# A change to a kernel

A Trainium2 kernel in raw Bass. Each change is traced through the code before it is run; then its result is given, and at the end why.

## The inputs

From the reference program:

~~~python
kernel_name = 'mk_adj_resnorm_d4_adj_r2_419e8f'
~~~

The reference program's inputs, by name, type and shape:

~~~text
x: float32 [64, 128, 256]
adj: float32 [64, 128, 128]
nodemask: bool [64, 128]
L0_gnn_W_qkv: float32 [256, 1536]
L0_gnn_W_out: float32 [512, 256]
L0_gnn_b_out: float32 [256]
L1_gnn_W1: float32 [512, 256]
L1_gnn_b1: float32 [512]
L1_gnn_gamma: float32 [512]
L1_gnn_beta: float32 [512]
L1_gnn_W2: float32 [256, 512]
L1_gnn_b2: float32 [256]
L2_gnn_Wv: float32 [256, 256]
L2_gnn_bv: float32 [256]
L2_gnn_aw: float32 [512, 1]
L2_gnn_ab: float32 [1]
L2_gnn_Wk: float32 [3, 256, 256]
L2_gnn_bk: float32 [3, 256]
L3_gnn_W: float32 [256, 512]
~~~

## The kernel

This version passes the check below. Parts that the changes do not touch are left out, as marked.

~~~python
from contextlib import ExitStack
import concourse.bass as bass
from concourse import mybir
F32 = mybir.dt.float32
F32R = mybir.dt.float32r
BF16 = mybir.dt.bfloat16
U8 = mybir.dt.uint8
ALU = mybir.AluOpType
ACT = mybir.ActivationFunctionType
AX_X = mybir.AxisListType.X
AX_XY = mybir.AxisListType.XY
P = 128
HEADS = 8
DH = 64
MIX = 0.33
# ... lines 16 to 21 left out
def gnn_stack_kernel(nc, x, adj, nodemask, W_qkv, W_out, b_out, W1, b1, gamma, beta, W2, b2,
                     Wv, bv, aw, ab, Wk, bk, W3, out):
    NG, N, D = x.shape
    G = 2
    ITERS = NG // G
    DC = D // P
    INNER = HEADS * DH
    IC = INNER // P
    DHID = W1.shape[0]
# ... lines 31 to 37 stand in the diff
        free = nc.sbuf_bytes_remaining - 64
# ... lines 39 to 41 left out
        def at(name, shape, dt=F32, keep=True):
            size = 1
            for n in shape[1:]:
                size *= n
            size *= {F32: 4, F32R: 4, BF16: 2, U8: 1}[dt]
            t = nc.alloc_sbuf_tensor_at(name, shape, dt, offset=place[0])
            place[0] += (size + 31) // 32 * 32
            assert place[0] <= arena_base + free - 32, (name, place[0])
            return t
        def pair(name, shape):
# ... lines 52 to 58 stand in the diff
        wk01 = pair("wk01", [P, DC, 2, D])
        wk2 = pair("wk2", [P, DC, D + 2])
        w3t = pair("w3t", [P, DC, 2, D])
        bout_bc = at("bout_bc", [P, D])
        b1_bc = at("b1_bc", [P, DHID])
# ... lines 64 to 75 stand in the diff
        mrow_r = at("mrow_r", [P, G, P], BF16)
        xin = at("xin", [P, G, D])
        adj_in = at("adj_in", [P, G, P])
        mask_bc8 = at("mask_bc8", [P, G * P], U8)
# ... lines 80 to 86 stand in the diff
        DHn = at("DHn", [P, G, P])
        DHT = at("DHT", [P, G, P])
# ... lines 89 to 98 stand in the diff
        x1 = at("x1", [P, G, D])
# ... lines 100 to 111 left out
        alT = pair("alT", [P, G, P])
        yv = at("yv", [P, G, D])
# ... lines 114 to 120 stand in the diff
        degb = at("degb", [P, G])
        dcol = at("dcol", [P, G, 2])
        dpos = at("dpos", [P, G])
        dsafe = at("dsafe", [P, G])
# ... lines 125 to 132 stand in the diff
        NORM0, NORMH, NORM1, NORM2, NORM3 = range(5)
# ... lines 134 to 137 left out
        adjT = at("adjT", [P, G, P])
        xT0 = pair("xT0", [P, DC, G, P])
# ... lines 140 to 146 stand in the diff
        w3_raw = at("w3_raw", [P, DC, 2 * D])
# ... lines 148 to 152 left out
        bk_raw = at("bk_raw", [P, 3, D])
# ... lines 154 to 160 stand in the diff
        bprod = at("bprod", [P, 2, D])
        bsum = at("bsum", [P, 1])
        mask8 = at("mask8", [NG, P], U8)
        maskf = at("maskf", [NG, P])
        assert place[0] <= early_base
        PS = ctx.enter_context(nc.psum_tensor("PS", [P, 8, 512], F32))
        bA, bB, bD, bC, bE, bP, bQ, bR = range(8)
        def sem(name):
            return ctx.enter_context(nc.semaphore(name))
        ld_wqkv, ld_wout, ld_w1, ld_w2, ld_w3, ld_wk, ld_wv, ld_gate, ld_vec, ld_mask, ld_gb = (
            sem(n) for n in ("ld_wqkv", "ld_wout", "ld_w1", "ld_w2", "ld_w3", "ld_wk", "ld_wv", "ld_gate",
# ... lines 172 to 178 stand in the diff
        set_wji = sem("set_wji")
        set_pe = sem("set_pe")
        set_copy = sem("set_copy")
        set_hi = sem("set_hi")
        set_lo = sem("set_lo")
# ... lines 184 to 200 stand in the diff
         act_u, act_aT, act_x1, act_al) = (
            sem("act_" + n) for n in ("ax", "relu", "hT", "xT2", "Z01", "Z2", "E", "Y", "xT3", "za", "zb", "u",
# ... lines 203 to 206 left out
            sem("dve_" + n) for n in ("ax", "hb", "mvh", "hT", "mv1", "xT2", "Z2", "sj", "al", "Y", "Yl", "o2",
                                      "mv2", "xT3", "zb", "o3", "mv3", "hn", "x2", "x3",
                                      "alw"))
        (pool_resid1, pool_rsh, pool_rs1, pool_rs2, pool_aT, pool_z0, pool_Yl, pool_out) = (
            sem("pool_" + n) for n in ("resid1", "rsh", "rs1", "rs2", "aT", "z0", "Yl", "out"))
# ... lines 212 to 214 left out
        class Steps:
            def __init__(self, eng, counter, i, per_group):
                self.eng, self.counter, self.i, self.per_group, self.n = eng, counter, i, per_group, 0
            def count(self, ins):
                self.n += 1
                ins.then_inc(self.counter, 1)
                return self.n
            def wait(self, n):
                self.eng.wait_ge(self.counter, self.i * self.per_group + n)
            def done(self, ins):
                self.wait(self.count(ins))
        raw = wqkv_raw
        splits = []
        for c in range(DC):
# ... lines 229 to 237 stand in the diff
        for c in range(DC):
# ... lines 239 to 256 stand in the diff
        og = out.rearrange("g n d -> n g d")
        mask_rows = nodemask.rearrange("(i g) n -> i (g n)", g=G)
        def set_up_done(eng):
            eng.wait_ge(set_hi, N_SPLITS)
            eng.wait_ge(set_lo, N_SPLITS - (FIRST_DERIVED - FIRST_FROM_SBUF))
# ... lines 262 to 268 stand in the diff
            eng.sem_inc(dve_past if eng is nc.vector else pool_past, 1)
        block = ctx.enter_context(nc.Block())
        @block.sync
        def _(sp):
# ... lines 273 to 290 left out
            def used(i):
                sp.wait_ge(pe_adjT, i + 1)
                sp.wait_ge(pe_xT0, i + 1)
# ... lines 294 to 301 stand in the diff
            used(0)
# ... lines 303 to 311 left out
        def _(pe):
            def mm3(dst, lhs, rhs, start=True, stop=True):
                pe.matmul(dst, lhs[0], rhs[0], start=start, stop=False)
                pe.matmul(dst, lhs[0], rhs[1], start=False, stop=False)
                return pe.matmul(dst, lhs[1], rhs[0], start=False, stop=stop)
            def both(t, *index):
                return t[0][index], t[1][index]
# ... lines 319 to 330 stand in the diff
                        last = pe.transpose(PS[:, bQ + k // 2, (k % 2) * D + c * P:(k % 2) * D + (c + 1) * P],
                                            w2_raw[:, c, k * P:(k + 1) * P], ident[:])
                last.then_inc(set_pe, 1)
# ... lines 334 to 339 left out
                for c in range(DC):
                    for t in range(2):
                        for o in range(DC):
# ... lines 343 to 358 stand in the diff
                                     start=(k == 0), stop=(k == HC - 1))
                last.then_inc(set_pe, 1)
                pe.wait_ge(set_maskf, 1)
                pe.transpose(PS[:, bB, 0:NG], maskf[:], ident[0:NG, 0:NG]).then_inc(set_pe, 1)
            def adjT_(i, j):
# ... lines 364 to 366 left out
                for g in range(G):
                    last = pe.transpose(PS[:, bA, g * P:(g + 1) * P], adj_in[:, g, :], ident[:])
# ... lines 369 to 375 stand in the diff
                                            xin[:, g, c * P:(c + 1) * P], ident[:])
                last.then_inc(pe_xT0, 1)
            def qk_(i, k):
                bank = (bC, bD)[k % 2]
# ... lines 380 to 386 stand in the diff
                    pe.wait_ge(act_qk, i * 4 + k - 1)
                for m in range(2 * k, 2 * k + 2):
                    t, h = m // 4, 2 * (m % 4)
                    for c in range(DC):
                        last = mm3(PS[:, bank, (m % 2) * G * P:(m % 2 + 1) * G * P],
                                   both(wqk, A, c, t, slice(h, h + 2)), both(xT0, A, c),
                                   start=(c == 0), stop=(c == DC - 1))
                last.then_inc(pe_qk, 1)
            def D_(i):
# ... lines 396 to 398 left out
                pe.wait_ge(dve_wone, i + 1)
                for g in range(G):
# ... lines 401 to 416 stand in the diff
                    last = pe.transpose(PS[:, bA, g * P:(g + 1) * P], DHn[:, g, :], ident[:])
                last.then_inc(pe_DHT, 1)
            def AT_(i):
                pe.wait_ge(act_DHT, i + 1)
                pe.wait_ge(pool_BHT, i * G + G)
                for g in range(G):
                    last = pe.matmul(PS[:, bA, g * P:(g + 1) * P], BHT[:, g, :], DHT[:, g, :], start=True, stop=True)
                last.then_inc(pe_AT, 1)
# ... lines 425 to 433 stand in the diff
                    pe.matmul(PS[:, banks[par], :], mrow_l[p:p + DH, t, :],
                              mrow_r[p:p + DH, t:t + 1, :].to_broadcast([DH, HEADS // 2, P]),
                              start=True, stop=False, skip_group_check=True)
                for k in range(HEADS // 2):
                    for par in range(2):
                        p = par * DH
                        last = pe.matmul(PS[:, banks[par], k * P:(k + 1) * P], qk[p:p + DH, k, t, :],
                                         qk[p:p + DH, QKB // 2 + k, t, :], start=False,
# ... lines 442 to 479 stand in the diff
                pe.wait_ge(dve_x1, j * G + g + 1)
                pe.wait_ge(act_AT, j + 1)
# ... lines 482 to 564 left out
            def group(i, j, n):
                F, B, L = i is not None, j is not None, n is not None
                if F:
# ... lines 568 to 621 stand in the diff
                    W_(i, 1)
# ... lines 623 to 650 left out
        def _(act):
# ... lines 652 to 655 left out
            copy = ACT.Copy
            def set_up():
                def move(dst, src, n):
                    act.wait_ge(set_pe, n)
# ... lines 660 to 666 stand in the diff
                        adjT_(0)
# ... lines 668 to 671 left out
                    if factor is None:
                        act.activation(hi, src, copy).then_inc(set_hi, 1)
                    else:
# ... lines 675 to 681 stand in the diff
                act.activation(adjT[:].rearrange("p g n -> p (g n)"), PS[:, bA, 0:G * P], copy).then_inc(act_adjT, 1)
            def xT0_(i):
# ... lines 684 to 692 stand in the diff
                act.wait_ge(pool_gate, i)
# ... lines 694 to 703 stand in the diff
                act.activation(adjTb[:], adjT[:], copy).then_inc(act_adjTb, 1)
# ... lines 705 to 719 stand in the diff
            def AT_(i):
# ... lines 721 to 735 stand in the diff
            def x1_(j, g):
                act.wait_ge(dve_x1, j * G + g + 1)
# ... lines 738 to 784 left out
            def group(i, j, n):
# ... lines 786 to 791 left out
                if F:
                    qk_(i, 2)
# ... lines 794 to 824 stand in the diff
                    al_(j, 0)
                    Z2_(j, 1)
# ... lines 827 to 840 stand in the diff
# ... lines 841 to 865 left out
        def _(dve):
# ... lines 867 to 878 stand in the diff
                    dve.wait_ge(set_prod, 2)
                    dve.tensor_reduce(wji[:], prod[:], AX_X, ALU.add).then_inc(set_wji, 1)
# ... lines 881 to 899 left out
            def low_part(lo, src, hi, hi_ready, value, done):
                dve.wait_ge(hi_ready, value)
                dve.tensor_tensor(lo, src, f32(hi), ALU.subtract).then_inc(done, 1)
# ... lines 903 to 912 left out
            def front(i):
                step = Steps(dve, dve_fstep, i, DVE_FSTEPS)
                counted = {}
                def xT0_():
                    low_part(xT0[1][:].rearrange("p c g n -> p (c g n)"), PS[:, bE, :],
                             xT0[0][:].rearrange("p c g n -> p (c g n)"), act_xT0, i + 1, dve_xT0)
                def incidence():
# ... lines 920 to 926 stand in the diff
                    step.done(dve.tensor_scalar(cnt[:], cnt[:], 1.0, None, ALU.max))
                    dve.reciprocal(Be[:], cnt[:]).then_inc(dve_Be, 1)
                    dve.wait_ge(a_in, i * 16 + 16)
                    dve.tensor_reduce(degf[:], adj_in[:], AX_X, ALU.add).then_inc(dve_deg, 1)
                def Dn_():
# ... lines 932 to 939 left out
                    dve.tensor_tensor(rA[:], Dn[:], dcol[:, :, 1], ALU.mult).then_inc(dve_Dn, 1)
# ... lines 941 to 974 stand in the diff
                    dve.wait_ge(pool_resid0, i + 1)
                    dve.tensor_tensor(ys0[:, t], PS[:, (bB, bD)[t], 0:D], ys0[:, t], ALU.add).then_inc(dve_y0, 1)
                def bn0_(t):
                    dve.wait_ge(dve_y0, i * G + t + 1)
                    counted[t] = step.count(dve.bn_stats(st[:, NORM0, t], ys0[:, t]))
                def mv0_(t):
# ... lines 981 to 987 stand in the diff
# ... lines 988 to 1076 left out
# ... lines 1077 to 1083 stand in the diff
# ... lines 1084 to 1087 left out
                if B:
# ... lines 1089 to 1092 left out
# ... lines 1093 to 1121 stand in the diff
# ... lines 1122 to 1124 left out
# ... lines 1125 to 1156 stand in the diff
# ... lines 1157 to 1200 left out
        def _(pool):
            def set_up():
# ... lines 1203 to 1206 left out
# ... lines 1207 to 1213 stand in the diff
                pool.memset(gate_c[:, 1:2], 0.0).then_inc(pool_const, 1)
                pool.memset(mhalf[:], -0.5).then_inc(pool_const, 1)
                pool.memset(eps_c[:], LN_EPS).then_inc(pool_const, 1)
                pool.memset(mask_ab[:], 0.0).then_inc(pool_const, 1)
# ... lines 1218 to 1232 stand in the diff
                    pool.tensor_tensor(prod[:, t], wv2_raw[:], aw_bc[:, t:t + 1, :].to_broadcast([P, DC, D]), ALU.mult)\
# ... lines 1234 to 1248 left out
            def front(i):
                step = Steps(pool, pool_fstep, i, POOL_FSTEPS)
                def operator():
                    pool.wait_ge(dve_Be, i + 1)
                    settle(pool)
                    for g in range(G):
                        pool.tensor_scalar(BHT[:, g], HT[:, g], Be[:, g:g + 1], None, ALU.mult)\
                            .then_inc(pool_BHT, 1)
                def resid_():
                    pool.wait_ge(x_in, i * 16 + 16)
                    pool.tensor_tensor(ys0[:], xin[:], bout_bc[:].unsqueeze(1).to_broadcast([P, G, D]), ALU.add)\
# ... lines 1260 to 1275 stand in the diff
# ... lines 1276 to 1302 left out
                return step, resid_, rsh_, rs1_, rs2_, out_, aT_, z0_, Yl_
# ... lines 1304 to 1310 stand in the diff
# ... lines 1311 to 1317 left out
                if B:
# ... lines 1319 to 1325 stand in the diff
# ... lines 1326 to 1350 left out
def kernel(**inputs):
# ... lines 1352 to 1357 left out
    for name in _INS:
# ... lines 1359 to 1362 left out
        args.append(nc.dram_tensor(f"in_{name}_dram", a.shape, _mybir.dt.from_np(a.dtype), kind="ExternalInput").ap())
    shape = tuple(inputs["x"].shape)
    args.append(nc.dram_tensor("out_0_dram", shape, _mybir.dt.float32, kind="ExternalOutput").ap())
# ... lines 1366 to 1368 left out
~~~

## The check

Each version is built for the chip and then run in the instruction-level simulator with its race detector on. The run must end, and the outputs must be finite and agree with the reference within bounds. A version can fail by a data race, a semaphore race, a deadlock, NaN or inf, wrong values, a read of memory that it has not written, or a refusal by the build. The simulator fills memory that was never written with NaN and refuses most reads of bytes that still belong to an earlier tile.

## Change 1, to the kernel above

~~~diff
--- before.py
+++ after.py
@@ -31,7 +31,6 @@
     HC = DHID // P
     QKB = 2 * INNER // P
     SCALE = float(DH) ** -0.5
-    VX = DH + 1
     assert N == P and D == 256 and DHID == 512 and INNER == 512 and QKB == 8
     ctx = ExitStack()
     with ctx:
@@ -52,7 +51,7 @@
             return at(name + "_hi", shape, F32R), at(name + "_lo", shape, F32R)
         ident = at("ident", [P, P])
         wqk = pair("wqk", [P, DC, 2, HEADS, DH])
-        wvo = pair("wvo", [P, DC, INNER + D])
+        wv = pair("wv", [P, DC, INNER])
         wout = pair("wout", [P, IC, D])
         w1t = pair("w1t", [P, DC, DHID])
         w2t = pair("w2t", [P, HC, D])
@@ -64,12 +63,12 @@
         b2_bc = at("b2_bc", [P, D])
         bk_bc = at("bk_bc", [P, D])
         bw_bc = at("bw_bc", [P, D])
-        mask33 = at("mask33", [P, NG])
+        mask_c = at("mask_c", [P, NG])
         gate_c = at("gate_c", [P, 2])
         mask_ab = at("mask_ab", [P, 4])
         mhalf = at("mhalf", [P, 1])
         eps_c = at("eps_c", [P, 1])
-        vext = at("vext", [P, G, HEADS, VX])
+        vh = at("vh", [P, G, HEADS, DH])
         z2 = pair("z2", [P, G, D + 2])
         wone = at("wone", [P, G, 2])
         mrow_l = at("mrow_l", [P, G, P], BF16)
@@ -80,7 +79,6 @@
         work_base = place[0]
         adjTb = at("adjTb", [P, G, P])
         gate = at("gate", [P, G, P])
-        gT = pair("gT", [P, G, P])
         aT = pair("aT", [P, G, P])
         HT = at("HT", [P, G, P])
         BHT = at("BHT", [P, G, P])
@@ -89,10 +87,8 @@
         AT = at("AT", [P, G, P])
         mbc = at("mbc", [P, G * P])
         xT2 = pair("xT2", [P, DC, G, P])
-        vo = pair("vo", [P, G, D])
         prob = at("prob", [P, 2, HEADS, P])
         probT = at("probT", [P, HEADS, P])
-        osb = at("osb", [P, HEADS, DH])
         oT = pair("oT", [P, G, IC, P])
         ys0 = at("ys0", [P, G, D])
         ysb = at("ysb", [P, G, D])
@@ -114,7 +110,7 @@
         yT = pair("yT", [P, G, D])
         za = at("za", [P, G, D])
         zb = pair("zb", [P, G, D])
-        m33 = at("m33", [P, G])
+        mcol = at("mcol", [P, G])
         cnt = at("cnt", [P, G])
         Be = at("Be", [P, G])
         degf = at("degf", [P, G])
@@ -125,8 +121,9 @@
         drec = at("drec", [P, G])
         Dn = at("Dn", [P, G])
         rA = at("rA", [P, G])
-        m8 = at("m8", [P, G, HEADS])
-        rl = at("rl", [P, G, 2, HEADS // 2])
+        neg_max = at("neg_max", [P, G, HEADS])
+        row_sum = at("row_sum", [P, G, HEADS])
+        rl = at("rl", [P, G, HEADS])
         sji = at("sji", [P, G, 3])
         den = at("den", [P, G])
         rden = at("rden", [P, G])
@@ -140,7 +137,6 @@
         qk = at("qk", [P, QKB, G, P])
         place[0] = work_base
         wqkv_raw = at("wqkv_raw", [P, DC, HEADS, 3, DH])
-        wv_flat = at("wv_flat", [P, DC, INNER])
         wout_raw = at("wout_raw", [P, IC, D])
         w1_raw = at("w1_raw", [P, HC, D])
         w2_raw = at("w2_raw", [P, DC, DHID])
@@ -154,7 +150,6 @@
         gamma_c = at("gamma_c", [P, HC])
         beta_c = at("beta_c", [P, HC])
         beta_bc = at("beta_bc", [P, HC, P])
-        wvT = at("wvT", [P, IC, D])
         w2T_raw = at("w2T_raw", [P, HC, D])
         prod = at("prod", [P, 2, DC, D])
         wji = at("wji", [P, 2, DC])
@@ -172,7 +167,6 @@
                              "ld_vec", "ld_mask", "ld_gb"))
         ident_ok = sem("ident_ok")
         pool_const = sem("pool_const")
-        set_flat = sem("set_flat")
         set_maskf = sem("set_maskf")
         set_beta = sem("set_beta")
         set_prod = sem("set_prod")
@@ -184,17 +178,17 @@
         set_pool_lo = sem("set_pool_lo")
         set_small = sem("set_small")
         x_in, a_in, m_in, y_out = (sem(n) for n in ("x_in", "a_in", "m_in", "y_out"))
-        (pe_adjT, pe_xT0, pe_qk, pe_D, pe_v, pe_vo, pe_DHT, pe_AT, pe_S, pe_PT, pe_PV, pe_OT, pe_y0) = (
-            sem("pe_" + n) for n in ("adjT", "xT0", "qk", "D", "v", "vo", "DHT", "AT", "S", "PT", "PV", "OT", "y0"))
-        (act_adjT, act_xT0, act_gate, act_qk, act_v, act_vo, act_DHT, act_AT, act_exp, act_PT, act_OT,
-         act_gT, act_adjTb, act_mrow, act_mbc) = (
-            sem("act_" + n) for n in ("adjT", "xT0", "gate", "qk", "v", "vo", "DHT", "AT", "exp", "PT", "OT",
-                                        "gT", "adjTb", "mrow", "mbc"))
-        (dve_xT0, dve_HT, dve_wone, dve_m33, dve_Be, dve_Dn, dve_DH, dve_vo, dve_sub, dve_O, dve_OT, dve_y0, dve_mv0,
-         dve_deg, dve_x1) = (sem("dve_" + n) for n in ("xT0", "HT", "wone", "m33", "Be", "Dn", "DH", "vo", "sub", "O", "OT", "y0",
-                                                "mv0", "deg", "x1"))
-        (pool_resid0, pool_BHT, pool_gate, pool_gT, pool_rs0) = (
-            sem("pool_" + n) for n in ("resid0", "BHT", "gate", "gT", "rs0"))
+        (pe_adjT, pe_xT0, pe_qk, pe_D, pe_v, pe_DHT, pe_AT, pe_S, pe_PT, pe_OT, pe_y0) = (
+            sem("pe_" + n) for n in ("adjT", "xT0", "qk", "D", "v", "DHT", "AT", "S", "PT", "OT", "y0"))
+        (act_adjT, act_xT0, act_gate, act_qk, act_v, act_DHT, act_AT, act_exp, act_PT, act_OT,
+         act_adjTb, act_mrow, act_mbc) = (
+            sem("act_" + n) for n in ("adjT", "xT0", "gate", "qk", "v", "DHT", "AT", "exp", "PT", "OT",
+                                        "adjTb", "mrow", "mbc"))
+        (dve_xT0, dve_HT, dve_wone, dve_mcol, dve_Be, dve_Dn, dve_DH, dve_max, dve_attn, dve_OT, dve_y0, dve_mv0,
+         dve_deg, dve_x1) = (sem("dve_" + n) for n in ("xT0", "HT", "wone", "mcol", "Be", "Dn", "DH", "max", "attn", "OT",
+                                                       "y0", "mv0", "deg", "x1"))
+        (pool_resid0, pool_BHT, pool_gate, pool_rs0) = (
+            sem("pool_" + n) for n in ("resid0", "BHT", "gate", "rs0"))
         (pe_ax, pe_h, pe_hT, pe_y1, pe_xT2, pe_Z01, pe_Z2, pe_si, pe_T1, pe_T2, pe_xT3, pe_Z3, pe_T3) = (
             sem("pe_" + n) for n in ("ax", "h", "hT", "y1", "xT2", "Z01", "Z2", "si", "T1", "T2", "xT3", "Z3", "T3"))
         (act_ax, act_relu, act_hT, act_xT2, act_Z01, act_Z2, act_E, act_Y, act_xT3, act_za, act_zb,
@@ -229,9 +223,9 @@
             splits.append((raw[:, c, :, 0:2, :].rearrange("p h t d -> p t h d"), wqk[0][:, c], wqk[1][:, c], None,
                            (ld_wqkv, 16)))
         for c in range(DC):
-            splits.append((raw[:, c, :, 2, :], wvo[0][:, c, 0:INNER].rearrange("p (h d) -> p h d", h=HEADS),
-                           wvo[1][:, c, 0:INNER].rearrange("p (h d) -> p h d", h=HEADS), None, (ld_wqkv, 16)))
-        SET_WVT, SET_W2T, SET_W1, SET_W3, SET_WVO, SET_BW, SET_MASK = 1, 2, 3, 4, 5, 6, 7
+            splits.append((raw[:, c, :, 2, :], wv[0][:, c].rearrange("p (h d) -> p h d", h=HEADS),
+                           wv[1][:, c].rearrange("p (h d) -> p h d", h=HEADS), None, (ld_wqkv, 16)))
+        SET_W2T, SET_W1, SET_W3, SET_BW, SET_MASK = 1, 2, 3, 4, 5
         FIRST_FROM_PSUM = len(splits)
         for c in range(DC):
             splits.append((PS[:, 2 + c, :], w1t[0][:, c], w1t[1][:, c], None, (set_pe, SET_W1)))
@@ -239,18 +233,16 @@
             splits.append((PS[:, 4 + c, :].rearrange("p (t o) -> p t o", t=2), w3t[0][:, c], w3t[1][:, c], None,
                            (set_pe, SET_W3)))
         FIRST_FROM_SBUF = len(splits)
-        splits.append((wout_raw[:], wout[0][:], wout[1][:], None, (ld_wout, 16)))
         for k in range(2):
             splits.append((wk_raw[:, k], wk01[0][:, :, k, :], wk01[1][:, :, k, :], None, (ld_wk, 48)))
         splits.append((wk_raw[:, 2], wk2[0][:, :, 0:D], wk2[1][:, :, 0:D], None, (ld_wk, 48)))
         FIRST_DERIVED = len(splits)
-        splits.append((PS[:, bQ, :].rearrange("p (c d) -> p c d", c=DC), wvo[0][:, :, INNER:], wvo[1][:, :, INNER:],
-                       None, (set_pe, SET_WVO)))
+        splits.append((wout_raw[:], wout[0][:], wout[1][:], MIX, (ld_wout, 16)))
         for k in range(HC):
-            splits.append((w2T_raw[:, k], w2t[0][:, k], w2t[1][:, k], gamma_c[:, k:k + 1], (set_copy, 2)))
+            splits.append((w2T_raw[:, k], w2t[0][:, k], w2t[1][:, k], gamma_c[:, k:k + 1], (set_copy, 1)))
         splits.append((wji[:].rearrange("p t c -> p c t"), wk2[0][:, :, D:], wk2[1][:, :, D:], None, (set_wji, 1)))
         N_SPLITS = len(splits)
-        N_COPIES = 4
+        N_COPIES = 3
         N_SMALL = 3
         xg = x.rearrange("g n d -> n g d")
         ag = adj.rearrange("g n m -> n g m")
@@ -262,7 +254,7 @@
             eng.wait_ge(set_pool_lo, FIRST_DERIVED - FIRST_FROM_SBUF)
             eng.wait_ge(set_copy, N_COPIES)
             eng.wait_ge(set_small, N_SMALL)
-            eng.wait_ge(pool_const, 12)
+            eng.wait_ge(pool_const, 11)
             eng.wait_ge(ld_vec, 16 * 3)
         dve_past, pool_past = sem("dve_past"), sem("pool_past")
         def settle(eng):
@@ -294,8 +286,10 @@
                 sp.wait_ge(dve_deg, i + 1)
                 sp.wait_ge(dve_DH, i * G + G)
                 sp.wait_ge(pool_resid0, i + 1)
-                sp.wait_ge(act_mbc, i + 1)
+                sp.wait_ge(act_mbc, i * G + G)
                 sp.wait_ge(act_mrow, i * 2 + 2)
+                sp.wait_ge(act_gate, i + 1)
+                sp.wait_ge(pool_gate, i + 1)
             def store_group(j):
                 sp.wait_ge(pool_out, j * G + G)
                 sp.dma_start(og[:, bass.ds(j * G, G), :], xout[:]).then_inc(y_out, 16)
@@ -319,12 +313,6 @@
             A = slice(None)
             def set_up():
                 pe.wait_ge(ident_ok, 2)
-                pe.wait_ge(set_flat, 1)
-                for k in range(IC):
-                    for c in range(DC):
-                        last = pe.transpose(PS[:, bA + k // 2, (k % 2) * D + c * P:(k % 2) * D + (c + 1) * P],
-                                            wv_flat[:, c, k * P:(k + 1) * P], ident[:])
-                last.then_inc(set_pe, 1)
                 pe.wait_ge(ld_w2, 16)
                 for k in range(HC):
                     for c in range(DC):
@@ -343,16 +331,10 @@
                             last = pe.transpose(PS[:, 4 + c, t * D + o * P:t * D + (o + 1) * P],
                                                 w3_raw[:, o, t * D + c * P:t * D + (c + 1) * P], ident[:])
                 last.then_inc(set_pe, 1)
-                pe.wait_ge(set_copy, 2)
+                pe.wait_ge(set_copy, 1)
                 pe.wait_ge(set_hi, FIRST_FROM_SBUF)
                 pe.wait_ge(set_lo, FIRST_FROM_SBUF)
                 group(None, None, 0)
-                pe.wait_ge(ld_wout, 16)
-                for c in range(DC):
-                    for k in range(IC):
-                        last = pe.matmul(PS[:, bQ, c * D:(c + 1) * D], wvT[:, k, c * P:(c + 1) * P], wout_raw[:, k, :],
-                                         start=(k == 0), stop=(k == IC - 1))
-                last.then_inc(set_pe, 1)
                 pe.wait_ge(set_beta, 1)
                 for k in range(HC):
                     last = pe.matmul(PS[:, bR, 0:D], beta_bc[:, k, :], w2T_raw[:, k, :],
@@ -369,7 +351,8 @@
                 last.then_inc(pe_adjT, 1)
             def xT0_(i):
                 pe.wait_ge(x_in, i * 16 + 16)
-                pe.wait_ge(dve_O, i * G)
+                pe.wait_ge(act_OT, i * G)
+                pe.wait_ge(dve_OT, i * G)
                 for c in range(DC):
                     for g in range(G):
                         last = pe.transpose(PS[:, bE, (c * G + g) * P:(c * G + g + 1) * P],
@@ -380,7 +363,8 @@
                 if k == 0:
                     pe.wait_ge(act_xT0, i + 1)
                     pe.wait_ge(dve_xT0, i + 1)
-                    pe.wait_ge(dve_O, i * G)
+                    pe.wait_ge(act_OT, i * G)
+                    pe.wait_ge(dve_OT, i * G)
                 if k == 1:
                     pe.wait_ge(dve_y0, i * G)
                 if k >= 2:
@@ -401,16 +385,10 @@
                     last = pe.matmul(PS[:, bA, 2 * g:2 * g + 2], HT[:, g, :], wone[:, g, :], start=True, stop=True)
                 last.then_inc(pe_D, 1)
             def v_(i, g):
-                bv_, bo_ = ((bB, bD), (bE, bC))[g]
                 for c in range(DC):
-                    last = mm3(PS[:, bv_, :], both(xT0, A, c, g), both(wvo, A, c, slice(0, INNER)),
+                    last = mm3(PS[:, (bB, bE)[g], :], both(xT0, A, c, g), both(wv, A, c),
                                start=(c == 0), stop=(c == DC - 1))
                 last.then_inc(pe_v, 1)
-                pe.wait_ge(act_qk, i * 4 + 4)
-                for c in range(DC):
-                    last = mm3(PS[:, bo_, 0:D], both(xT0, A, c, g), both(wvo, A, c, slice(INNER, INNER + D)),
-                               start=(c == 0), stop=(c == DC - 1))
-                last.then_inc(pe_vo, 1)
             def DHT_(i):
                 pe.wait_ge(dve_DH, i * G + G)
                 for g in range(G):
@@ -425,9 +403,8 @@
             def S_(i, t):
                 if t == 0:
                     pe.wait_ge(act_mrow, i * 2 + 2)
+                    pe.wait_ge(act_qk, i * 4 + 4)
                 pe.wait_ge(act_v, i * G + t + 1)
-                pe.wait_ge(act_vo, i * G + t + 1)
-                pe.wait_ge(dve_vo, i * G + t + 1)
                 banks = ((bB, bD), (bC, bE))[t]
                 for par in range(2):
                     p = par * DH
@@ -442,38 +419,33 @@
                                          stop=(k == HEADS // 2 - 1), skip_group_check=True)
                 last.then_inc(pe_S, 1)
             def PT_(i, t):
-                pe.wait_ge(act_exp, i * G + t + 1)
+                pe.wait_ge(dve_attn, i * G + t + 1)
+                if t == 1:
+                    pe.wait_ge(act_PT, i * G + 1)
                 for h in range(HEADS):
                     last = pe.transpose(PS[:, (bB, bD)[h // 4], (h % 4) * P:(h % 4 + 1) * P], prob[:, t, h, :],
                                         ident[:])
                 last.then_inc(pe_PT, 1)
-            def PV_(i, t, half):
+            def PV_(i, t):
                 if t == 0:
-                    pe.wait_ge(dve_sub, i * G + G)
+                    pe.wait_ge(act_exp, i * 2 * G + 2 * G)
                     pe.wait_ge(act_v, i * G + G)
                 pe.wait_ge(act_PT, i * G + t + 1)
-                for slot in range(half * HEADS // 2, (half + 1) * HEADS // 2):
-                    h = 2 * (slot % 4) + slot // 4
-                    last = pe.matmul(PS[:, (bC, bE)[h // 4], (h % 4) * VX:(h % 4 + 1) * VX], probT[:, slot, :],
-                                     vext[:, t, h, :], start=True, stop=True)
-                if half == 1:
-                    last.then_inc(pe_PV, 1)
-            def OT_(i, t, j):
-                pe.wait_ge(dve_O, i * G + t + 1)
-                if t == 0 and j is not None:
-                    pe.wait_ge(act_E, j * 2 * G + 2 * G)
-                for k in range(IC):
-                    last = pe.transpose(PS[:, bP, k * P:(k + 1) * P], osb[:, 2 * k:2 * k + 2, :], ident[:])
+                for k in range(HEADS // 2):
+                    for par in range(2):
+                        last = pe.matmul(PS[par * DH:(par + 1) * DH, (bC, bE)[t], k * P:(k + 1) * P],
+                                         vh[:, t, 2 * k + par, :], probT[:, par * (HEADS // 2) + k, :],
+                                         start=True, stop=True)
                 last.then_inc(pe_OT, 1)
             def W_(i, t):
                 pe.wait_ge(act_OT, i * G + t + 1)
                 pe.wait_ge(dve_OT, i * G + t + 1)
                 if t == 0:
-                    pe.wait_ge(pool_gT, i + 1)
-                dst = PS[:, (bB, bD)[t], 0:D]
+                    pe.wait_ge(act_PT, i * G + G)
                 for k in range(IC):
-                    mm3(dst, both(oT, A, t, k), both(wout, A, k), start=(k == 0), stop=False)
-                mm3(dst, both(gT, A, t), both(vo, A, t), start=False, stop=True).then_inc(pe_y0, 1)
+                    last = mm3(PS[:, (bB, bD)[t], 0:D], both(oT, A, t, k), both(wout, A, k),
+                               start=(k == 0), stop=(k == IC - 1))
+                last.then_inc(pe_y0, 1)
             def ax_(j, g, n):
                 if g == 1 and n is not None:
                     pe.wait_ge(act_adjT, n + 1)
@@ -568,54 +540,49 @@
                     qk_(i, 2)
                 if B:
                     h_(j, 0)
+                if F:
+                    qk_(i, 3)
+                if B:
                     h_(j, 1)
                 if F:
-                    qk_(i, 3)
                     D_(i)
                     v_(i, 0)
+                    v_(i, 1)
+                    S_(i, 0)
+                    DHT_(i)
                 if B:
                     hT_(j, 0)
+                if F:
+                    S_(i, 1)
+                if B:
                     hT_(j, 1)
                 if F:
-                    DHT_(i)
-                    v_(i, 1)
+                    AT_(i)
                 if B:
                     y1_(j, 0)
                     y1_(j, 1)
                 if F:
-                    AT_(i)
-                    S_(i, 0)
+                    PT_(i, 0)
                 if B:
                     xT2_(j)
-                if F:
-                    S_(i, 1)
-                if B:
                     Z_(j, 0, i)
                 if F:
-                    PT_(i, 0)
+                    PT_(i, 1)
+                    PV_(i, 0)
                 if B:
                     Z_(j, 1, i)
                     si_(j, 0)
-                if F:
-                    PV_(i, 0, 0)
-                if B:
                     si_(j, 1)
                 if F:
-                    PV_(i, 0, 1)
-                    PT_(i, 1)
+                    PV_(i, 1)
                 if B:
                     T1_(j, 0)
                     T1_(j, 1)
                 if F:
-                    OT_(i, 0, j)
-                    PV_(i, 1, 0)
-                    PV_(i, 1, 1)
+                    W_(i, 0)
                 if B:
                     T2_(j, 0)
                     T2_(j, 1)
-                if F:
-                    OT_(i, 1, j)
-                    W_(i, 0)
                 if L:
                     xT0_(n)
                 if F:
@@ -660,7 +627,6 @@
                     act.activation(dst, src, copy).then_inc(set_copy, 1)
                 for n, (src, hi, lo, factor, (ready, value)) in enumerate(splits):
                     if n == FIRST_FROM_PSUM:
-                        move(wvT[:].rearrange("p (b k) d -> p b (k d)", b=2), PS[:, bA:bA + 2, :], SET_WVT)
                         move(w2T_raw[:].rearrange("p (b k) d -> p b (k d)", b=2), PS[:, bQ:bQ + 2, :], SET_W2T)
                     if n == FIRST_FROM_SBUF:
                         xT0_(0)
@@ -675,7 +641,7 @@
                         act.wait_ge(ld_gb, 32)
                         act.activation(hi, src, copy, scale=factor).then_inc(set_hi, 1)
                 move(bw_bc[:], PS[:, bR, 0:D], SET_BW)
-                move(mask33[:], PS[:, bB, 0:NG], SET_MASK)
+                move(mask_c[:], PS[:, bB, 0:NG], SET_MASK)
             def adjT_(i):
                 act.wait_ge(pe_adjT, i + 1)
                 act.wait_ge(act_adjTb, i)
@@ -684,9 +650,9 @@
                 act.wait_ge(pe_xT0, i + 1)
                 act.activation(xT0[0][:].rearrange("p c g n -> p (c g n)"), PS[:, bE, :], copy).then_inc(act_xT0, 1)
             def gate_(i):
-                act.wait_ge(act_adjT, i + 1)
-                act.wait_ge(pool_gT, i)
-                act.activation(gate[:], adjT[:], ACT.Exp, scale=-1.0).then_inc(act_gate, 1)
+                act.wait_ge(a_in, i * 16 + 16)
+                act.wait_ge(dve_attn, i * G)
+                act.activation(gate[:], adj_in[:], ACT.Exp, scale=-1.0).then_inc(act_gate, 1)
             def mask_(i):
                 act.wait_ge(m_in, i * 16 + 16)
                 act.wait_ge(pe_S, i * G)
@@ -694,10 +660,10 @@
                 for dst, a in ((mrow_l, 0), (mrow_r, 2)):
                     act.activation(dst[:].rearrange("p g n -> p (g n)"), mask_bc8[:], ACT.Identity,
                                    bias=mask_ab[:, a + 1:a + 2], scale=mask_ab[:, a:a + 1]).then_inc(act_mrow, 1)
-                act.activation(mbc[:], mask_bc8[:], copy).then_inc(act_mbc, 1)
-            def gT_(i):
-                act.wait_ge(pool_gate, i + 1)
-                act.activation(gT[0][:], gate[:], copy).then_inc(act_gT, 1)
+                act.wait_ge(dve_mcol, i + 1)
+                for g in range(G):
+                    act.activation(mbc[:, g * P:(g + 1) * P], mask_bc8[:, g * P:(g + 1) * P], copy,
+                                   scale=mcol[:, g:g + 1]).then_inc(act_mbc, 1)
             def carry(i):
                 act.wait_ge(dve_al, i * G)
                 act.wait_ge(pool_aT, i)
@@ -705,15 +671,11 @@
             def qk_(i, k):
                 act.wait_ge(pe_qk, i * 4 + k + 1)
                 act.activation(qk[:, 2 * k:2 * k + 2].rearrange("p m g n -> p (m g n)"),
-                               PS[:, (bC, bD)[k % 2], :], copy).then_inc(act_qk, 1)
+                               PS[:, (bC, bD)[k % 2], :], copy, scale=SCALE if k < 2 else 1.0).then_inc(act_qk, 1)
             def v_(i, g):
-                bv_, bo_ = ((bB, bD), (bE, bC))[g]
                 act.wait_ge(pe_v, i * G + g + 1)
-                act.activation(vext[:, g, :, 0:DH], PS[:, bv_, :].rearrange("p (h d) -> p h d", h=HEADS), copy)\
+                act.activation(vh[:, g], PS[:, (bB, bE)[g], :].rearrange("p (h d) -> p h d", h=HEADS), copy)\
                     .then_inc(act_v, 1)
-                act.wait_ge(pe_vo, i * G + g + 1)
-                act.wait_ge(dve_m33, i + 1)
-                act.activation(vo[0][:, g, :], PS[:, bo_, 0:D], copy, scale=m33[:, g:g + 1]).then_inc(act_vo, 1)
             def DHT_(i):
                 act.wait_ge(pe_DHT, i + 1)
                 act.activation(DHT[:].rearrange("p g n -> p (g n)"), PS[:, bA, 0:G * P], copy).then_inc(act_DHT, 1)
@@ -721,15 +683,22 @@
                 act.wait_ge(pe_AT, i + 1)
                 act.activation(AT[:].rearrange("p g n -> p (g n)"), PS[:, bA, 0:G * P], copy).then_inc(act_AT, 1)
             def exp_(i, t):
-                act.wait_ge(dve_sub, i * G + t + 1)
-                act.activation(prob[:, t], prob[:, t], ACT.Exp, scale=SCALE).then_inc(act_exp, 1)
+                act.wait_ge(dve_max, i * G + t + 1)
+                for h in range(HEADS):
+                    bank = ((bB, bD), (bC, bE))[t][h // (HEADS // 2)]
+                    k = h % (HEADS // 2)
+                    last = act.activation(prob[:, t, h, :], PS[:, bank, k * P:(k + 1) * P], ACT.Exp,
+                                          bias=neg_max[:, t, h:h + 1], accum_out=row_sum[:, t, h:h + 1])
+                    if k == HEADS // 2 - 1:
+                        last.then_inc(act_exp, 1)
             def PT_(i, t):
                 act.wait_ge(pe_PT, i * G + t + 1)
+                act.wait_ge(pe_OT, i * G + t)
                 act.activation(probT[:].rearrange("p (b k) n -> p b (k n)", b=2), PS[:, bB:bD + 1, :], copy)\
                     .then_inc(act_PT, 1)
             def OT_(i, t):
                 act.wait_ge(pe_OT, i * G + t + 1)
-                act.activation(oT[0][:, t].rearrange("p k n -> p (k n)"), PS[:, bP, :], copy).then_inc(act_OT, 1)
+                act.activation(oT[0][:, t].rearrange("p k n -> p (k n)"), PS[:, (bC, bE)[t], :], copy).then_inc(act_OT, 1)
             def u_(j, g):
                 act.wait_ge(dve_Dn, j + 1)
                 act.activation(resid[:, g], bw_bc[:], copy, scale=rA[:, g:g + 1]).then_inc(act_u, 1)
@@ -794,31 +763,34 @@
                     mask_(i)
                 if B:
                     relu_(j, 0)
+                if F:
+                    qk_(i, 3)
+                if B:
                     relu_(j, 1)
                 if F:
-                    qk_(i, 3)
                     v_(i, 0)
+                    v_(i, 1)
                 if B:
                     aT_(j)
                     hT_(j, 0)
                 if F:
                     DHT_(i)
+                    exp_(i, 0)
                 if B:
                     hT_(j, 1)
                 if F:
-                    v_(i, 1)
+                    exp_(i, 1)
                     AT_(i)
-                    gT_(i)
                 if B:
                     xT2_(j)
                 if F:
-                    exp_(i, 0)
+                    PT_(i, 0)
                 if B:
                     Z01_(j, 0)
                     Z2_(j, 0)
                 if F:
-                    PT_(i, 0)
-                    exp_(i, 1)
+                    PT_(i, 1)
+                    OT_(i, 0)
                 if B:
                     E_(j, 0)
                     E_(j, 1)
@@ -827,14 +799,12 @@
                     al_(j, 1)
                     Z01_(j, 1)
                 if F:
-                    PT_(i, 1)
-                    OT_(i, 0)
+                    OT_(i, 1)
                 if B:
                     Y_(j, 0)
                     Y_(j, 1)
                 if F:
                     carry(i)
-                    OT_(i, 1)
                 if L:
                     xT0_(n)
                     adjT_(n)
@@ -867,12 +837,9 @@
             def f32(t):
                 return t.bitcast(F32)
             def set_up():
-                dve.wait_ge(ld_wqkv, 16)
-                dve.tensor_copy(wv_flat[:].rearrange("p c (h d) -> p c h d", h=HEADS), wqkv_raw[:, :, :, 2, :])\
-                    .then_inc(set_flat, 1)
                 def rows():
                     dve.wait_ge(ld_mask, 16)
-                    dve.tensor_scalar(maskf[:], mask8[:], MIX, None, ALU.mult).then_inc(set_maskf, 1)
+                    dve.tensor_scalar(maskf[:], mask8[:], 1.0, None, ALU.mult).then_inc(set_maskf, 1)
                     dve.wait_ge(ld_gb, 32)
                     dve.tensor_copy(beta_bc[:], beta_c[:].unsqueeze(2).to_broadcast([P, HC, P])).then_inc(set_beta, 1)
                 def gate_vectors():
@@ -920,7 +887,7 @@
                     dve.wait_ge(act_adjT, i + 1)
                     dve.tensor_scalar(HT[:], adjT[:], 0.0, None, ALU.not_equal).then_inc(dve_HT, 1)
                     dve.tensor_copy(wone[:, :, 0:1], adjT[:, :, 0:1]).then_inc(dve_wone, 1)
-                    dve.tensor_copy(m33[:], mask33[:, bass.ds(i * G, G)]).then_inc(dve_m33, 1)
+                    dve.tensor_copy(mcol[:], mask_c[:, bass.ds(i * G, G)]).then_inc(dve_mcol, 1)
                 def counts():
                     dve.wait_ge(dve_HT, i + 1)
                     step.done(dve.tensor_reduce(cnt[:], HT[:], AX_X, ALU.add))
@@ -941,34 +908,23 @@
                     for g in range(G):
                         dve.tensor_scalar(DHn[:, g], adj_in[:, g], 0.0, Dn[:, g:g + 1], ALU.not_equal, ALU.mult)\
                             .then_inc(dve_DH, 1)
-                def vo_(g):
-                    dve.wait_ge(act_vo, i * G + g + 1)
-                    dve.scalar_tensor_tensor(vo[1][:, g], PS[:, (bD, bC)[g], 0:D], m33[:, g:g + 1], f32(vo[0][:, g]),
-                                             ALU.mult, ALU.subtract).then_inc(dve_vo, 1)
-                def scores(t):
+                def max_(t):
                     dve.wait_ge(pe_S, i * G + t + 1)
-                    return (PS[:, bB:bD + 1, :], PS[:, bC:bE + 1, :])[t].rearrange("p b (h n) -> p b h n", n=P)
-                def max_(t):
-                    s = scores(t)
-                    step.done(dve.tensor_reduce(m8[:, t].rearrange("p (b h) -> p b h", b=2), s, AX_X, ALU.max))
-                def sub_(t):
-                    s = scores(t)
-                    m = m8[:, t].rearrange("p (b h) -> p b h", b=2).unsqueeze(3).to_broadcast([P, 2, HEADS // 2, P])
-                    dve.tensor_tensor(prob[:, t].rearrange("p (b h) n -> p b h n", b=2), s, m, ALU.subtract)\
-                        .then_inc(dve_sub, 1)
-                def heads(t):
-                    dve.wait_ge(pe_PV, i * G + t + 1)
-                    return PS[:, bC:bE + 1, 0:HEADS // 2 * VX].rearrange("p b (h d) -> p b h d", d=VX)
-                def rl_(t):
-                    counted[t] = step.count(dve.reciprocal(rl[:, t], heads(t)[:, :, :, DH]))
-                def O_(t):
-                    o = heads(t)
-                    step.wait(counted[t])
-                    dve.tensor_tensor(osb[:].rearrange("p (b h) d -> p b h d", b=2), o[:, :, :, 0:DH],
-                                      rl[:, t].unsqueeze(3).to_broadcast([P, 2, HEADS // 2, DH]), ALU.mult)\
-                        .then_inc(dve_O, 1)
+                    scores = (PS[:, bB:bD + 1, :], PS[:, bC:bE + 1, :])[t].rearrange("p b (h n) -> p (b h) n", n=P)
+                    dve.tensor_reduce(neg_max[:, t], scores, AX_X, ALU.max, negate=True).then_inc(dve_max, 1)
+                def norm_(t, half):
+                    hs = slice(half * (HEADS // 2), (half + 1) * (HEADS // 2))
+                    dve.wait_ge(act_exp, i * 2 * G + 2 * t + half + 1)
+                    step.done(dve.reciprocal(rl[:, t, hs], row_sum[:, t, hs]))
+                    if t == 0 and half == 0:
+                        dve.wait_ge(pool_gate, i + 1)
+                    for h in range(hs.start, hs.stop):
+                        last = dve.scalar_tensor_tensor(prob[:, t, h, :], prob[:, t, h, :], rl[:, t, h:h + 1], gate[:, t],
+                                                        ALU.mult, ALU.add)
+                    if half == 1:
+                        last.then_inc(dve_attn, 1)
                 def OT_(t):
-                    low_part(oT[1][:, t].rearrange("p k n -> p (k n)"), PS[:, bP, :],
+                    low_part(oT[1][:, t].rearrange("p k n -> p (k n)"), PS[:, (bC, bE)[t], :],
                              oT[0][:, t].rearrange("p k n -> p (k n)"), act_OT, i * G + t + 1, dve_OT)
                 def y0_(t):
                     dve.wait_ge(pe_y0, i * G + t + 1)
@@ -981,7 +937,7 @@
                     aggregate(step, counted[t], NORM0, t, dve_mv0)
                 def x1_(t):
                     normalise(x1[:, t], ys0[:, t], NORM0, t, pool_rs0, i * G + t + 1, dve_x1)
-                return step, xT0_, incidence, counts, Dn_, vo_, max_, sub_, rl_, O_, OT_, y0_, bn0_, mv0_, x1_
+                return step, xT0_, incidence, counts, Dn_, max_, norm_, OT_, y0_, bn0_, mv0_, x1_
             def back(j):
                 step = Steps(dve, dve_bstep, j, DVE_BSTEPS)
                 counted = {}
@@ -1077,7 +1033,7 @@
             def group(i, j, n):
                 F, B, L = i is not None, j is not None, n is not None
                 if F:
-                    fstep, _, incidence, counts, Dn_, vo_, max_, sub_, rl_, O_, fOT_, y0_, bn0_, mv0_, x1_ = front(i)
+                    fstep, _, incidence, counts, Dn_, max_, norm_, fOT_, y0_, bn0_, mv0_, x1_ = front(i)
                 if B:
                     (bstep, ax_, hb_, hstats_, hn_, hT_, y1_, x2_, xT2_, xT3_, Z_, z2_, gmax_, al_, all_, den_, Y_, Yl_, o2_, y2_, bn2_, mv2_, x3_, deg_, zb_,
                      o3_) = back(j)
@@ -1093,29 +1049,31 @@
                     hn_(1)
                 if F:
                     Dn_()
-                    vo_(0)
+                    max_(0)
                 if B:
                     hT_(0)
                     deg_()
                 if F:
                     counts()
+                    max_(1)
                 if B:
                     hT_(1)
                 if F:
-                    vo_(1)
+                    norm_(0, 0)
                 if B:
                     y1_(0)
+                if F:
+                    norm_(0, 1)
+                if B:
                     y1_(1)
                     x2_(0)
                     x2_(1)
                 if F:
-                    max_(0)
+                    norm_(1, 0)
                 if B:
                     xT2_()
                 if F:
-                    sub_(0)
-                    max_(1)
-                    sub_(1)
+                    norm_(1, 1)
                 if B:
                     Z_(0)
                     z2_(0)
@@ -1125,32 +1083,22 @@
                     gmax_(1)
                     al_(1)
                 if F:
-                    rl_(0)
+                    fOT_(0)
                 if B:
                     all_(0)
                     z2_(1)
                     all_(1)
                 if F:
-                    O_(0)
+                    fOT_(1)
                 if B:
                     den_()
                     Y_(0)
                     Y_(1)
-                if F:
-                    fOT_(0)
-                if B:
                     Yl_()
-                if F:
-                    rl_(1)
-                    O_(1)
-                if B:
                     o2_(0)
                     o2_(1)
                     y2_(0)
                     y2_(1)
-                if F:
-                    fOT_(1)
-                if B:
                     bn2_(0)
                     bn2_(1)
                     mv2_(0)
@@ -1207,7 +1155,6 @@
                 pool.dma_start(bout_bc[:], b_out.partition_broadcast(P)).then_inc(ld_vec, 16)
                 pool.dma_start(b1_bc[:], b1.partition_broadcast(P)).then_inc(ld_vec, 16)
                 pool.dma_start(b2_bc[:], b2.partition_broadcast(P)).then_inc(ld_vec, 16)
-                pool.memset(vext[:, :, :, DH:VX], 1.0 / MIX).then_inc(pool_const, 1)
                 pool.memset(z2[0][:, :, D:D + 2].bitcast(F32), 1.0).then_inc(pool_const, 1)
                 pool.memset(z2[1][:, :, D:D + 2].bitcast(F32), 0.0).then_inc(pool_const, 1)
                 pool.memset(wone[:, :, 1:2], 1.0).then_inc(pool_const, 1)
@@ -1218,15 +1165,15 @@
                 rows = 2
                 for base in (0, DH):
                     for col, second in enumerate((1.0, 0.0, BIG, -BIG)):
-                        pool.wait_ge(pool_const, 8)
+                        pool.wait_ge(pool_const, 7)
                         last = pool.memset(mask_ab[base:base + rows, col:col + 1], second)
                     last.then_inc(pool_const, 1)
-                pool.wait_ge(pool_const, 10)
+                pool.wait_ge(pool_const, 9)
                 for base in (0, DH):
                     for col, first in enumerate((BIG, -BIG, 0.0, 1.0)):
                         last = pool.memset(mask_ab[base:base + 1, col:col + 1], first)
                     last.then_inc(pool_const, 1)
-                pool.wait_ge(pool_const, 12)
+                pool.wait_ge(pool_const, 11)
                 pool.wait_ge(ld_wv, 16)
                 pool.wait_ge(ld_gate, 16 * 4)
                 for t in range(2):
@@ -1260,16 +1207,13 @@
                         .then_inc(pool_resid0, 1)
                 def gate_():
                     pool.wait_ge(act_gate, i + 1)
-                    pool.wait_ge(act_mbc, i + 1)
+                    pool.wait_ge(act_mbc, i * G + G)
                     flat = gate[:].rearrange("p g n -> p (g n)")
-                    step.done(pool.tensor_tensor(gate[:], gate[:], adjT[:], ALU.add))
+                    step.done(pool.tensor_tensor(gate[:], gate[:], adj_in[:], ALU.add))
                     pool.tensor_tensor(flat, flat, mbc[:], ALU.mult).then_inc(pool_gate, 1)
-                def gT_():
-                    pool.wait_ge(act_gT, i + 1)
-                    pool.tensor_tensor(gT[1][:], gate[:], gT[0][:].bitcast(F32), ALU.subtract).then_inc(pool_gT, 1)
                 def rs0_(t):
                     scale(step, NORM0, t, dve_mv0, i * G + t + 1).then_inc(pool_rs0, 1)
-                return step, operator, resid_, gate_, gT_, rs0_
+                return step, operator, resid_, gate_, rs0_
             def back(j):
                 step = Steps(pool, pool_bstep, j, POOL_BSTEPS)
                 def resid_(g):
@@ -1304,7 +1248,7 @@
             def group(i, j, n):
                 F, B = i is not None, j is not None
                 if F:
-                    fstep, operator, fresid_, gate_, gT_, rs0_ = front(i)
+                    fstep, operator, fresid_, gate_, rs0_ = front(i)
                 if B:
                     bstep, resid_, rsh_, rs1_, rs2_, out_, aT_, z0_, Yl_ = back(j)
                 if B:
@@ -1319,7 +1263,6 @@
                     rs1_(0)
                     rs1_(1)
                 if F:
-                    gT_()
                     fresid_()
                 if B:
                     aT_()
~~~

### Trace

1. Hunks in order.
 - VX goes. `wvo` becomes `wv`, and `mask33` becomes `mask_c`. `vext` becomes `vh`. `gT`, `vo`, `osb`, `wv_flat` and `wvT` go. `m33` becomes `mcol`, and `m8` becomes `neg_max`. `row_sum` is new and `rl` is reshaped.
 - Semaphores set_flat, pe_vo, pe_PV, act_vo, act_gT, dve_m33, dve_vo, dve_sub, dve_O and pool_gT go. dve_max, dve_attn and dve_mcol come.
 - `splits` moves wout to the derived part with factor MIX. SET_* is renumbered, N_COPIES is 3, pool_const is 11.
 - SP's `used` gains act_gate and pool_gate and counts act_mbc by G.
 - PE: v_, S_, PT_, PV_ and W_ change, OT_ goes, the order is new.
 - ACT: gate from adj_in, scaled mbc, scaled q, exp per head, OT from bC/bE.
 - DVE: max_, norm_ and fOT_ replace the old chain. Pool: no vext memset, no gT_.

2. Is the algebra kept? Before, the ones column held 1/MIX, so the reciprocal gave MIX/sum, and the gate term carried m33 = MIX*mask. Now `prob*rl + gate` is the whole matrix, multiplied by V and then by MIX*W_out. The gate moves from adjT, used as lhsT, to adj_in with queries on partitions, where the prob rows are. mbc is mask[key] along the free axis times `mcol` per query. maskf is scaled by 1.0, so MIX is applied once. Same function.

3. Is SCALE on the right half? m = 2k, 2k+1 and t = m//4, so k = 0, 1 are q and `scale=SCALE if k < 2` touches only q. The mask rows add BIG(mq*mk-1), formerly shrunk by 0.125 and now not. Unmasked entries get 0. Masked ones lie further down, and a fully masked row still subtracts its own max. No new infinity appears from the printed lines.

4. Set-up counts. PE increments set_pe after w2T, W1, W3, BW and mask: 1 to 5, as the constants say. set_copy counts w2T, bw_bc and mask_c: 3. The remaining printed pool_const wait changes go 8→7, 10→9, 12→11, one memset fewer. Pool lo has wk0, wk1 and wk2; set_lo takes the rest by formula. The lo code for a factor is left out; the gamma splits already use a factor, and 0.33 is an immediate. Bank bR receives the beta product after `set_copy, 1`, which read bQ and bR. Closed.

5. Space. The work area loses gT 2048, vo 4096, osb 2048 and gains row_sum 64: 8128 less. The raw area loses wv_flat 4096 and wvT 4096: 8192 less. `assert place[0] <= early_base` therefore gains 64 bytes, if early_base follows the work area (its line is left out). The permanent part shrinks.

6. Step counters: DVE_FSTEPS is not in the diff. Before, max_ gave 2 and rl_ gave 2. Now norm_ gives one `step.done` for each (t, half): 4. Equal. Pool's gate_ keeps its one, and gT_ had none. So `i * per_group + n` stays right at i = 1 and at the last trip.

7. PSUM banks, in group i.
 - v_(0) is in bB, v_(1) in bE. xT0's readers of bE are awaited at qk_ k = 0.
 - S_(0) uses bB and bD after act_v i*2+1 and act_qk i*4+4. S_(1) uses bC and bE after act_v i*2+2; bC's last qk reader is inside act_qk 4.
 - PT_(0) rewrites bB and bD after dve_attn i*2+1. That follows act_exp for both halves, and exp followed max_. PT_(1) waits act_PT i*2+1.
 - PV_(0) writes bC and waits act_exp i*4+4, so exp_(1) has left bC and bE. W_(0) waits act_PT i*2+2.
 - xT0_(n) and the next qk_ wait act_OT and dve_OT n*2, the last readers of bE and bC. The next qk_ k = 1 waits dve_y0 for bD.
No two engines are left unordered on one bank.

8. Is PV legal and correctly laid out? lhsT is vh[:, t, 2k+par, :], 128 by 64; rhs is probT slot par*4+k, 128 by 128. The output is on partitions par*64 to par*64+63. The Trainium skill's page on TensorE lets an output start at 0/32/64/96, that start choosing the column tile. S_ puts head 2k+par in slot par*4+k, and exp_ keeps slots. Row par*64+d of chunk k is inner index (2k+par)*64+d, which wout's chunks match. Each product starts and stops alone, so the bit clearing described on the skill's PSUM page harms no open sum.

9. SBUF reuse.
 - prob: exp_(i) follows dve_max, then pe_S(i), then PT_ of i-1 in PE order. The skill says matmuls complete in program order.
 - row_sum: the reciprocal of i-1 precedes dve_max(i) in DVE order. neg_max: DVE waited act_exp of i-1.
 - rl: `step.done` awaits the reciprocal before the scalar is read, which the skill's Vector page demands on one engine.
 - gate: ACT waits dve_attn i*2, and DVE read it after pool_gate. mbc: ACT waits pool_gate i.
 - probT: ACT PT_(t) waits pe_OT i*2+t. oT: the new pe_OT follows W_ of i-1 on PE.
 - adj_in and mask_bc8: `used` now waits act_gate, pool_gate and act_mbc i*2+2.
 - mcol: DVE rewrites it after act_adjT of the next group, an ACT instruction behind mask_(i).
 - adjT: ACT's dve_mcol wait orders DVE's reads before the next adjT_. Pool no longer reads adjT.

10. Deadlock walk. ACT mask_ now waits dve_mcol before relu_. DVE incidence must not stand behind relu's results; its place is among left-out lines, before the block ending in hn_(1). PE: qk_3, h_1, D, v0, v1, S0, DHT; S0 needs ACT v_(0). ACT exp_(0) needs max_(0), which DVE runs after Dn_ and needs D from PE. Then hT_(0) on PE, ACT (ahead of exp_(0)) and DVE; counts gives Be; Pool's operator and gate_ follow; norm_(0,0) needs pool_gate. PE AT_ needs BHT, available by then. PT_(0) needs norm_(0,1), which lies behind y1_(0) on DVE; PE issues y1 before PT_(0). PT_(1) needs norm_(1,1) behind DVE xT2_, and PE xT2_ stands before PT_(1). ACT PT_(1) needs pe_OT i*2+1 from PV_(0), which needs only act_PT i*2+1. fOT_(1) needs PV_(1), which PE issues before T1. Y_ and T2 come later. No cycle appears.

11. Operands. scalar_tensor_tensor has prob and gate in SBUF at partition 0 and an SBUF scalar. max_ reads one PSUM tensor; the merged (b h) stride is uniform since 4*128 = 512. fOT_ has one PSUM input. Pool's gate_ reads adj_in, gate and mbc, all SBUF. accum_out takes a [P,1] fp32 destination, and act_exp is raised by the last of four FIFO activations.

12. Weighing. No fault is found in printed lines. The riskiest new access is PV_(0) writing bC and PT_(0) rewriting bB and bD over scores; `pe.wait_ge(act_exp, i * 2 * G + 2 * G)` and the dve_attn wait close them. What remains open is left-out code: incidence's place and any wait on a removed name. The forecast is a pass.

Verdict before the run: it passes the check (chance of passing: 79 in 100).

### Result

The version passed the check.

## Why change 1 passed

A near version failed with a data race:

~~~text
RaceCondition: Single-core race (core 0)
WRITE(probT_98) without proper synchronization with prior op READ(probT_98) which is PE instruction #138, but this WRITE is only synchronized with PE instructions through #137.
Prior Instruction I-438 :  PE Matmult wait:S[act_PT]>=1 out=[dt.float32@PS_set+1536:[[4096, 64], [1, 128]]] in=[dt.float32@probT_98_set:[[1024, 128], [1, 128]], dt.float32@vh_76_set:[[1024, 128], [1, 64]]] start_tensor_calc=True stop_tensor_calc=True tile_size=(128, 64) tile_position=(0, 0) 
[cut]
~~~

From that version to this one:

~~~diff
--- before.py
+++ after.py
@@ -694,4 +694,5 @@
             def PT_(i, t):
                 act.wait_ge(pe_PT, i * G + t + 1)
+                act.wait_ge(pe_OT, i * G + t)
                 act.activation(probT[:].rearrange("p (b k) n -> p b (k n)", b=2), PS[:, bB:bD + 1, :], copy)\
                     .then_inc(act_PT, 1)
~~~

The buffer that the near version breaks is `probT`. It has one slot, `probT = at("probT", [P, HEADS, P])`, and ACT fills it for t = 0 and again for t = 1. PE issues `PT_(i, 1)` before `PV_(i, 0)`. So `act.wait_ge(pe_PT, i * G + t + 1)` at t = 1 covers the transposes but none of the PV matmuls that read the t = 0 contents. `act.wait_ge(pe_OT, i * G + t)` closes this: at i = 0, t = 1 it asks for 1, which `PV_(0, 0)` raises on its last matmul. At t = 0 it asks for i*2, covering the previous group.

The near version lacks only that line. Its message names a PE matmul reading `probT_98` and `vh_76`, waiting `act_PT`>=1, writing 64 partitions at 1536 = 3*512, bank bC: the first matmul of `PV_(0, 0)`. "Through #137" is likely the last transpose of `PT_(0, 1)`, and the writer, whose entry is cut, likely ACT's `PT_(0, 1)`.

The deciding rule comes from message and code: a wait orders PE only up to the instruction whose increment meets it.

On a chip. No chip run of this version is shown, and a pass in the simulator leaves that open.

The trace in hindsight. The forecast was right. Step 9 decided it: "probT: ACT PT_(t) waits pe_OT i*2+t", the line the near version lacks, though step 12 ranked other accesses as riskiest. Step 10 is false in "which needs only act_PT i*2+1": `PV_(0)` also waits `act_exp` i*4+4 and `act_v` i*2+2. ACT issues both before `PT_(1)`, so no cycle follows. The recounts of 8128, 8192 and 64 bytes and of four step counts hold.

Step 5's `early_base`, step 7's back-path banks, and step 10's place of incidence and Pool order rested on left-out lines. The pass settles for the simulator the doubts about incidence's place and waits on removed names.

To carry over. When a change reorders producer and consumer stages over a single-slot buffer, check that the refill's waits cover the last reader, since the counter of the stage supplying the new data may be raised before those reads are issued.
